# Interaction-tower kernel: turn blocks interleaved with the gram steps, half-table loads, a narrower gram stationary operand and a regrouped first MLP layer

A Trainium2 kernel in raw Bass, reviewed for correctness before it was run.

## The reference

~~~python
import numpy as np
import jax
import jax.numpy as jnp
def _softmax(x, axis=-1):
    return jax.nn.softmax(x, axis=axis)
def _gelu(x):
    return jax.nn.gelu(x, approximate=True)
def _silu(x):
    return jax.nn.silu(x)
def _sigmoid(x):
    return jax.nn.sigmoid(x)
def _layernorm(x, axis=-1, eps=1e-05):
    m = jnp.mean(x, axis=axis, keepdims=True)
    v = jnp.var(x, axis=axis, keepdims=True)
    return (x - m) / jnp.sqrt(v + eps)
def _scatter_add(tgt, idx, src, axis=0):
    return tgt.at[idx].add(src)
def _segment_sum(src, seg, n):
    return jax.ops.segment_sum(src, seg, n)
kernel_name = 'mk_dlrm_tower_d1_rec_r8_4fa472'
def setup_inputs(seed: int=0):
    np.random.seed(seed)
    _w = jnp.asarray
    def _rec_inputs():
        import jax
        import jax.numpy as jnp
        _tk = jax.random.key(seed)
        ids = jnp.stack([jax.random.randint(jax.random.fold_in(_tk, 200 + f), (512,), 0, v, jnp.int32) for f, v in enumerate([125000, 12500, 1000, 1250, 12500, 12500, 1250, 12500, 1250, 1000, 1000, 1000, 1000, 1000, 1000, 1250, 1000, 12500, 1250, 1000, 12500, 1000, 1250, 1000, 12500, 1000])], axis=1)
        tbl_0 = 0.05 * jax.random.normal(jax.random.fold_in(_tk, 500 + 0), (125000, 128), jnp.float32)
        tbl_1 = 0.05 * jax.random.normal(jax.random.fold_in(_tk, 500 + 1), (12500, 128), jnp.float32)
        tbl_2 = 0.05 * jax.random.normal(jax.random.fold_in(_tk, 500 + 2), (1000, 128), jnp.float32)
        tbl_3 = 0.05 * jax.random.normal(jax.random.fold_in(_tk, 500 + 3), (1250, 128), jnp.float32)
        tbl_4 = 0.05 * jax.random.normal(jax.random.fold_in(_tk, 500 + 4), (12500, 128), jnp.float32)
        tbl_5 = 0.05 * jax.random.normal(jax.random.fold_in(_tk, 500 + 5), (12500, 128), jnp.float32)
        tbl_6 = 0.05 * jax.random.normal(jax.random.fold_in(_tk, 500 + 6), (1250, 128), jnp.float32)
        tbl_7 = 0.05 * jax.random.normal(jax.random.fold_in(_tk, 500 + 7), (12500, 128), jnp.float32)
        tbl_8 = 0.05 * jax.random.normal(jax.random.fold_in(_tk, 500 + 8), (1250, 128), jnp.float32)
        tbl_9 = 0.05 * jax.random.normal(jax.random.fold_in(_tk, 500 + 9), (1000, 128), jnp.float32)
        tbl_10 = 0.05 * jax.random.normal(jax.random.fold_in(_tk, 500 + 10), (1000, 128), jnp.float32)
        tbl_11 = 0.05 * jax.random.normal(jax.random.fold_in(_tk, 500 + 11), (1000, 128), jnp.float32)
        tbl_12 = 0.05 * jax.random.normal(jax.random.fold_in(_tk, 500 + 12), (1000, 128), jnp.float32)
        tbl_13 = 0.05 * jax.random.normal(jax.random.fold_in(_tk, 500 + 13), (1000, 128), jnp.float32)
        tbl_14 = 0.05 * jax.random.normal(jax.random.fold_in(_tk, 500 + 14), (1000, 128), jnp.float32)
        tbl_15 = 0.05 * jax.random.normal(jax.random.fold_in(_tk, 500 + 15), (1250, 128), jnp.float32)
        tbl_16 = 0.05 * jax.random.normal(jax.random.fold_in(_tk, 500 + 16), (1000, 128), jnp.float32)
        tbl_17 = 0.05 * jax.random.normal(jax.random.fold_in(_tk, 500 + 17), (12500, 128), jnp.float32)
        tbl_18 = 0.05 * jax.random.normal(jax.random.fold_in(_tk, 500 + 18), (1250, 128), jnp.float32)
        tbl_19 = 0.05 * jax.random.normal(jax.random.fold_in(_tk, 500 + 19), (1000, 128), jnp.float32)
        tbl_20 = 0.05 * jax.random.normal(jax.random.fold_in(_tk, 500 + 20), (12500, 128), jnp.float32)
        tbl_21 = 0.05 * jax.random.normal(jax.random.fold_in(_tk, 500 + 21), (1000, 128), jnp.float32)
        tbl_22 = 0.05 * jax.random.normal(jax.random.fold_in(_tk, 500 + 22), (1250, 128), jnp.float32)
        tbl_23 = 0.05 * jax.random.normal(jax.random.fold_in(_tk, 500 + 23), (1000, 128), jnp.float32)
        tbl_24 = 0.05 * jax.random.normal(jax.random.fold_in(_tk, 500 + 24), (12500, 128), jnp.float32)
        tbl_25 = 0.05 * jax.random.normal(jax.random.fold_in(_tk, 500 + 25), (1000, 128), jnp.float32)
        _rk = jax.random.fold_in(_tk, 7)
        r_dense = -0.000520686 + 1.00062 * jax.random.normal(jax.random.fold_in(_rk, 101), (512, 128), jnp.float32)
        W_top1 = 0.0456912 * jax.random.normal(jax.random.fold_in(_tk, 801), (479, 512), jnp.float32)
        W_top2 = 0.0441942 * jax.random.normal(jax.random.fold_in(_tk, 802), (512, 256), jnp.float32)
        W_top3 = 0.0625 * jax.random.normal(jax.random.fold_in(_tk, 803), (256, 1), jnp.float32)
        b_top1 = jnp.zeros((512,), jnp.float32)
        b_top2 = jnp.zeros((256,), jnp.float32)
        return (r_dense, ids, tbl_0, tbl_1, tbl_2, tbl_3, tbl_4, tbl_5, tbl_6, tbl_7, tbl_8, tbl_9, tbl_10, tbl_11, tbl_12, tbl_13, tbl_14, tbl_15, tbl_16, tbl_17, tbl_18, tbl_19, tbl_20, tbl_21, tbl_22, tbl_23, tbl_24, tbl_25, W_top1, b_top1, W_top2, b_top2, W_top3)
    r_dense, ids, tbl_0, tbl_1, tbl_2, tbl_3, tbl_4, tbl_5, tbl_6, tbl_7, tbl_8, tbl_9, tbl_10, tbl_11, tbl_12, tbl_13, tbl_14, tbl_15, tbl_16, tbl_17, tbl_18, tbl_19, tbl_20, tbl_21, tbl_22, tbl_23, tbl_24, tbl_25, W_top1, b_top1, W_top2, b_top2, W_top3 = _rec_inputs()
    def _L0_rec_setup():
        import jax, jax.numpy as jnp
        import numpy as np
        B, NUM_EMBS, D = (2048, 26, 128)
        key = jax.random.key(seed)
        k1, k2 = jax.random.split(key)
        dense = jax.random.normal(k1, (B, D), dtype=jnp.float32)
        embs = jax.random.normal(k2, (B, NUM_EMBS, D), dtype=jnp.float32)
        return {'dense': dense, 'embs': embs}
    _L0_rec_all = _L0_rec_setup()
    _L0_rec_in = {k: v for k, v in _L0_rec_all.items() if k in ()}
    del _L0_rec_all
    return {'r_dense': r_dense, 'ids': ids, 'tbl_0': tbl_0, 'tbl_1': tbl_1, 'tbl_2': tbl_2, 'tbl_3': tbl_3, 'tbl_4': tbl_4, 'tbl_5': tbl_5, 'tbl_6': tbl_6, 'tbl_7': tbl_7, 'tbl_8': tbl_8, 'tbl_9': tbl_9, 'tbl_10': tbl_10, 'tbl_11': tbl_11, 'tbl_12': tbl_12, 'tbl_13': tbl_13, 'tbl_14': tbl_14, 'tbl_15': tbl_15, 'tbl_16': tbl_16, 'tbl_17': tbl_17, 'tbl_18': tbl_18, 'tbl_19': tbl_19, 'tbl_20': tbl_20, 'tbl_21': tbl_21, 'tbl_22': tbl_22, 'tbl_23': tbl_23, 'tbl_24': tbl_24, 'tbl_25': tbl_25, 'W_top1': W_top1, 'b_top1': b_top1, 'W_top2': W_top2, 'b_top2': b_top2, 'W_top3': W_top3}
def reference(r_dense, ids, tbl_0, tbl_1, tbl_2, tbl_3, tbl_4, tbl_5, tbl_6, tbl_7, tbl_8, tbl_9, tbl_10, tbl_11, tbl_12, tbl_13, tbl_14, tbl_15, tbl_16, tbl_17, tbl_18, tbl_19, tbl_20, tbl_21, tbl_22, tbl_23, tbl_24, tbl_25, W_top1, b_top1, W_top2, b_top2, W_top3):
    import jax
    import jax.numpy as jnp
    def _L0_rec_ref(dense, embs):
        import jax, jax.numpy as jnp
        import numpy as np
        B, NUM_EMBS, D = (2048, 26, 128)
        T = jnp.concatenate([dense[:, None, :], embs], axis=1)
        N = T.shape[1]
        Z = jnp.einsum('bnd,bmd->bnm', T, T)
        iu0, iu1 = jnp.triu_indices(N, k=1)
        return Z[:, iu0, iu1]
    e = jnp.stack([tbl_0[ids[:, 0]], tbl_1[ids[:, 1]], tbl_2[ids[:, 2]], tbl_3[ids[:, 3]], tbl_4[ids[:, 4]], tbl_5[ids[:, 5]], tbl_6[ids[:, 6]], tbl_7[ids[:, 7]], tbl_8[ids[:, 8]], tbl_9[ids[:, 9]], tbl_10[ids[:, 10]], tbl_11[ids[:, 11]], tbl_12[ids[:, 12]], tbl_13[ids[:, 13]], tbl_14[ids[:, 14]], tbl_15[ids[:, 15]], tbl_16[ids[:, 16]], tbl_17[ids[:, 17]], tbl_18[ids[:, 18]], tbl_19[ids[:, 19]], tbl_20[ids[:, 20]], tbl_21[ids[:, 21]], tbl_22[ids[:, 22]], tbl_23[ids[:, 23]], tbl_24[ids[:, 24]], tbl_25[ids[:, 25]]], axis=1)
    z = _L0_rec_ref(r_dense, e)
    z = z.reshape(z.shape[0], -1)
    h = jnp.concatenate([z, r_dense], axis=1)
    h = jnp.maximum(h @ W_top1 + b_top1, 0.0)
    h = jnp.maximum(h @ W_top2 + b_top2, 0.0)
    y = h @ W_top3
    return y
_drawn_inputs = setup_inputs
def setup_inputs(seed=0):
    import zlib
    import numpy as np
    out = dict(_drawn_inputs(seed))
    spreads = {'b_top1': (0.0, 0.1), 'b_top2': (0.0, 0.1)}
    factors = {}
    for name, (base, spread) in spreads.items():
        noise = np.random.default_rng([zlib.crc32(name.encode()), seed]).standard_normal(out[name].shape)
        drawn = base * np.exp(spread * noise) if base else spread * noise
        out[name] = jnp.asarray(drawn.astype(out[name].dtype))
    for name, factor in factors.items():
        out[name] = (out[name] * factor).astype(out[name].dtype)
    return out
~~~

## The kernel before

This version passed the check below.

~~~python
import concourse.bass as bass
from concourse import mybir
from contextlib import ExitStack
P = 128
BATCH = 512
TILES = BATCH // P
TABLES = 26
LOOKED_UP = [2, 9, 10, 11, 12, 13, 14, 16, 19, 21]
LOOKUP_ROWS = 1000
LOOKUP_CHUNKS = 8
LOOKUP_K = LOOKUP_ROWS // LOOKUP_CHUNKS
LOOKUP_SPRAY = 112
GATHERED = [f for f in range(TABLES) if f not in LOOKED_UP]
LOOKUPS = len(LOOKED_UP)
ITEM_TABLE = [None] + GATHERED + LOOKED_UP
ITEMS = len(ITEM_TABLE)
TURNED_ITEMS = 1 + len(GATHERED)
SLOT = 32
QUADS = P // SLOT
GROUPS = P // QUADS
ITEM_GROUP = 4
ITEM_GROUPS = -(-TURNED_ITEMS // ITEM_GROUP)
PARTNERS = ITEMS - 1
GROUPS_PER_BANK = 4
GRAM_BANKS = 2
GRAM_STEPS = GROUPS // (GROUPS_PER_BANK * GRAM_BANKS)
PAIR_COLS = 378
PAIR_CHUNKS = 3
PAIR_K = PAIR_COLS // PAIR_CHUNKS
H1, H2 = 512, 256
H1_CHUNKS, H2_CHUNKS = H1 // P, H2 // P
H1_HALF = H1_CHUNKS // 2
TABLE_BUFS = 3
SPLIT_BUFS = 2
LOOKUP_HALVES = 2
HALF_CHUNKS = LOOKUP_CHUNKS // LOOKUP_HALVES
WARM_UP = 14
LOOKUP = "lookup"
TURN = "turn"
GRAM = "gram"
PAIRS = "pairs"
LAYER1, LAYER2, SCORE = "layer1", "layer2", "score"
def step_order():
    early = [(TURN, (t, q)) for t in range(2) for q in range(ITEM_GROUPS)]
    order = []
    for k in range(LOOKUPS):
        order.append((LOOKUP, k))
        if k and early:
            order.append(early.pop(0))
    order += early
    order += [(GRAM, (0, s)) for s in range(GRAM_STEPS)]
    for t in range(1, TILES):
        if t >= 2:
            order += [(TURN, (t, q)) for q in range(ITEM_GROUPS)]
        between = {0: [], 1: [(PAIRS, t - 1)], 2: [(LAYER1, t - 1)], 3: [(LAYER2, t - 1), (SCORE, t - 1)]}
        if t == TILES - 1:
            between = {0: [], 1: [(PAIRS, t - 1)], 2: [], 3: [(LAYER1, t - 1), (LAYER2, t - 1), (SCORE, t - 1)]}
        for s in range(GRAM_STEPS):
            order.append((GRAM, (t, s)))
            order += between[s]
    return order + [(kind, TILES - 1) for kind in (PAIRS, LAYER1, LAYER2, SCORE)]
ORDER = step_order()
def block_owners():
    owners, counts = {}, {"act": 0, "dve": 0}
    first_gram = ORDER.index((GRAM, (0, 0)))
    for at, step in enumerate(ORDER):
        if step[0] not in (LOOKUP, TURN, PAIRS):
            continue
        late = step[0] == TURN and step[1][0] >= 2
        engine = "dve" if late and step[1][1] % 2 == 0 else "act"
        counts[engine] += 1
        bank = len(owners) % (BLOCK_BANKS if at < first_gram else 2)
        owners[step] = (len(owners), bank, engine, counts[engine])
    return owners
BLOCK_BANKS = 4
BLOCKS = block_owners()
def bank_before(step):
    number, bank, _, _ = BLOCKS[step]
    before = [s for s in BLOCKS if BLOCKS[s][0] < number and BLOCKS[s][1] == bank]
    return before[-1] if before else None
def pair_rectangles():
    return [
        (1, 28, 14, 0, 14, 14),
        (2, 14, 7, 0, 7, 7),
        (4, 7, 3, 0, 4, 3),
        (4, 7, 1, 0, 1, 1),
        (4, 7, 2, 0, 1, 2),
        (4, 7, 5, 3, 2, 2),
        (4, 7, 4, 3, 1, 1),
        (4, 7, 6, 5, 1, 1),
    ]
def pair_order():
    return [
        (g * apart + n0 + n, g * apart + m0 + m)
        for repeats, apart, m0, n0, ms, ns in pair_rectangles()
        for g in range(repeats)
        for m in range(ms)
        for n in range(ns)
    ]
def dlrm_tower(nc, ids, ids_by_table, dense, tables, w1_pairs, w1_dense, w2, small, out):
    f32 = mybir.dt.float32
    f32r = mybir.dt.float32r
    i32 = mybir.dt.int32
    u32 = mybir.dt.uint32
    ALU = mybir.AluOpType
    ACT = mybir.ActivationFunctionType
    with ExitStack() as ctx:
        def sb(name, shape, dt=f32):
            return ctx.enter_context(nc.sbuf_tensor(name, shape, dt))
        def ps(name, shape):
            return ctx.enter_context(nc.psum_tensor(name, shape, f32))
        def sem(name):
            return ctx.enter_context(nc.semaphore(name))
        index = sb("index", [P, TILES, TABLES], u32)
        rows = sb("rows", [P, TILES, TURNED_ITEMS, P])
        wanted = sb("wanted", [P, TABLE_BUFS, BATCH], i32)
        table = sb("table", [P, TABLE_BUFS, LOOKUP_CHUNKS, P])
        table_hi = sb("table_hi", [P, SPLIT_BUFS, LOOKUP_CHUNKS, P], f32r)
        table_lo = sb("table_lo", [P, SPLIT_BUFS, LOOKUP_CHUNKS, P], f32r)
        one_hot = sb("one_hot", [P, 2, LOOKUP_CHUNKS, BATCH], f32r)
        minus_first_row = sb("minus_first_row", [P, 1])
        wanted_chunk = sb("wanted_chunk", [P, 2, BATCH])
        ident = sb("ident", [P, P])
        zeros = sb("zeros", [P, P])
        items_t = sb("items_t", [P, TILES, GROUPS, QUADS, SLOT])
        dense_t = sb("dense_t", [P, TILES, P])
        pair_by_n = sb("pair_by_n", [P, 2, ITEMS, GROUPS])
        pair_by_b = sb("pair_by_b", [P, 36 * SLOT])
        pairs = sb("pairs", [P, 2, PAIR_COLS])
        pairs_t = sb("pairs_t", [PAIR_K, PAIR_CHUNKS, P])
        h1_t = sb("h1_t", [P, H1_CHUNKS, P])
        h2_t = sb("h2_t", [P, H2_CHUNKS, P])
        y = sb("y", [P, TILES])
        w1p = sb("w1p", [PAIR_K, PAIR_CHUNKS, H1])
        w1d = sb("w1d", [P, H1])
        w2s = sb("w2s", [P, H1_CHUNKS, H2])
        smalls = sb("smalls", [P, H1_CHUNKS + 2 * H2_CHUNKS])
        b1 = smalls[:, 0:H1_CHUNKS]
        b2 = smalls[:, H1_CHUNKS:H1_CHUNKS + H2_CHUNKS]
        w3 = smalls[:, H1_CHUNKS + H2_CHUNKS:H1_CHUNKS + 2 * H2_CHUNKS]
        blocks = [ps(f"block{i}", [P, ITEM_GROUP, P]) for i in range(BLOCK_BANKS)]
        gram = [ps(f"gram{i}", [P, GRAM_BANKS, 512]) for i in range(2)]
        mlp = blocks[2:4]
        ids_in = sem("ids_in")
        dense_in = sem("dense_in")
        wanted_in = [sem(f"wanted_in{k}") for k in range(LOOKUPS)]
        table_in = [sem(f"table_in{k}") for k in range(LOOKUPS)]
        numbered = sem("numbered")
        hi_done = sem("hi_done")
        lo_done = sem("lo_done")
        chunk_done = sem("chunk_done")
        one_hot_done = sem("one_hot_done")
        w1_in = sem("w1_in")
        w2_in = sem("w2_in")
        small_in = sem("small_in")
        rows_in = [[sem(f"rows_in{t}_{q}") for q in range(ITEM_GROUPS)] for t in range(TILES)]
        ident_zero = sem("ident_zero")
        ident_done = sem("ident_done")
        pads_done = sem("pads_done")
        block_done = sem("block_done")
        block_moved = {"act": sem("block_moved_act"), "dve": sem("block_moved_dve")}
        gram_done = sem("gram_done")
        gram_moved_dve = sem("gram_moved_dve")
        gram_moved_act = sem("gram_moved_act")
        pairs_by_sample = sem("pairs_by_sample")
        pairs_packed = sem("pairs_packed")
        h1_done = sem("h1_done")
        h1_moved = [sem("h1_moved_act"), sem("h1_moved_dve")]
        h2_done = sem("h2_done")
        h2_moved = [sem("h2_moved_act"), sem("h2_moved_dve")]
        y_done = sem("y_done")
        y_moved = sem("y_moved")
        out_done = sem("out_done")
        def group_items(q):
            return range(ITEM_GROUP * q, min(ITEM_GROUP * (q + 1), TURNED_ITEMS))
        block = ctx.enter_context(nc.Block())
        @block.sync
        def _(sp):
            for k, f in enumerate(LOOKED_UP):
                if k >= TABLE_BUFS:
                    sp.wait_ge(chunk_done, k - TABLE_BUFS + 1)
                    sp.wait_ge(hi_done, LOOKUP_HALVES * (k - TABLE_BUFS + 1))
                    sp.wait_ge(lo_done, LOOKUP_HALVES * (k - TABLE_BUFS + 1))
                src = tables[f].rearrange("(k c) d -> k c d", c=LOOKUP_CHUNKS)
                sp.dma_start(table[0:LOOKUP_SPRAY, k % TABLE_BUFS, :, :], src[0:LOOKUP_SPRAY]).then_inc(table_in[k], 16)
                sp.dma_start(table[LOOKUP_SPRAY:LOOKUP_K, k % TABLE_BUFS, :, :], src[LOOKUP_SPRAY:]).then_inc(table_in[k], 16)
                sp.dma_start(wanted[:, k % TABLE_BUFS, :], ids_by_table[f:f + 1, :].to_broadcast([P, BATCH])).then_inc(wanted_in[k], 16)
                if k == 0:
                    sp.dma_start(rows[:, :, 0, :], dense.rearrange("(p t) d -> p t d", t=TILES)).then_inc(dense_in, 16)
            sp.dma_start(w1p[:, :, :], w1_pairs.rearrange("(c k) n -> k c n", k=PAIR_K)).then_inc(w1_in, 16)
            sp.dma_start(w1d[:, :], w1_dense).then_inc(w1_in, 16)
            sp.dma_start(w2s[:, :, :], w2.rearrange("(c k) n -> k c n", k=P)).then_inc(w2_in, 16)
            sp.dma_start(smalls[:, :], small).then_inc(small_in, 16)
            sp.wait_ge(y_moved, TILES)
            sp.dma_start(out.rearrange("(p t) o -> p (t o)", t=TILES), y[:, :]).then_inc(out_done, 16)
            sp.wait_ge(out_done, 16)
        @block.gpsimd
        def _(pool):
            nc.gpsimd.memset(zeros[:, :], 0.0)
            nc.gpsimd.memset(ident[:, :], 0.0).then_inc(ident_zero, 1)
            pool.wait_ge(ident_zero, 1)
            nc.gpsimd.affine_select(out=ident[:, :], in_=ident[:, :], compare_op=ALU.not_equal, fill=1.0, base=0,
                                    pattern=[[-1, P]], channel_multiplier=1).then_inc(ident_done, 1)
            nc.gpsimd.iota(minus_first_row[:, :], pattern=[[0, 1]], base=0, channel_multiplier=-LOOKUP_CHUNKS,
                           allow_small_or_imprecise_dtypes=True).then_inc(numbered, 1)
            pool.wait_ge(ids_in, 16)
            for t in range(TILES):
                for q in range(ITEM_GROUPS):
                    for i in group_items(q):
                        if i == 0:
                            continue
                        pool.indirect_dma_start(
                            rows[:, t, i, :], None, tables[ITEM_TABLE[i]][:, :],
                            bass.IndirectOffsetOnAxis(ap=index[:, t, ITEM_TABLE[i]:ITEM_TABLE[i] + 1], axis=0),
                        ).then_inc(rows_in[t][q], 16)
        @block.tensor
        def _(pe):
            def bank_free(step):
                before = bank_before(step)
                if before:
                    _, _, engine, count = BLOCKS[before]
                    pe.wait_ge(block_moved[engine], count)
                return blocks[BLOCKS[step][1]]
            def lookup(k):
                out_d = bank_free((LOOKUP, k))[:, :, :].rearrange("d i b -> d (i b)")
                for h in range(LOOKUP_HALVES):
                    for part, part_done in ((table_hi, hi_done), (table_lo, lo_done)):
                        pe.wait_ge(part_done, LOOKUP_HALVES * k + h + 1)
                        for c in range(HALF_CHUNKS * h, HALF_CHUNKS * (h + 1)):
                            if part is table_hi:
                                pe.wait_ge(one_hot_done, LOOKUP_CHUNKS * k + c + 1)
                            last = nc.tensor.matmul(out_d, part[0:LOOKUP_K, k % SPLIT_BUFS, c, :], one_hot[0:LOOKUP_K, k % 2, c, :],
                                                    start=(part is table_hi and c == 0),
                                                    stop=(part is table_lo and c == LOOKUP_CHUNKS - 1))
                last.then_inc(block_done, 1)
            def turn(t, q):
                gathered = len([i for i in group_items(q) if i > 0])
                bank = bank_free((TURN, (t, q)))
                pe.wait_ge(rows_in[t][q], 16 * gathered)
                if t == 0 and q == 0:
                    pe.wait_ge(ident_done, 1)
                    pe.wait_ge(dense_in, 16)
                for k, i in enumerate(group_items(q)):
                    last = nc.tensor.transpose(bank[:, k, :], rows[:, t, i, :], ident[:, :])
                last.then_inc(block_done, 1)
            def products(t, s):
                if s == 0:
                    needed = [(TURN, (t, q)) for q in range(ITEM_GROUPS)] + [(LOOKUP, k) for k in range(LOOKUPS)]
                    for name in ("act", "dve"):
                        counts = [BLOCKS[x][3] for x in needed if BLOCKS[x][2] == name]
                        if counts:
                            pe.wait_ge(block_moved[name], max(counts))
                    if t == 0:
                        pe.wait_ge(pads_done, 1)
                step = GRAM_STEPS * t + s
                if step >= 2:
                    pe.wait_ge(gram_moved_dve, step - 1)
                    pe.wait_ge(gram_moved_act, step - 1)
                cols = QUADS * PARTNERS
                for bank in range(GRAM_BANKS):
                    for k in range(GROUPS_PER_BANK):
                        samples = items_t[:, t, (s * GRAM_BANKS + bank) * GROUPS_PER_BANK + k, :, :]
                        last = nc.tensor.matmul(gram[step % 2][:, bank, cols * k:cols * (k + 1)],
                                                samples.rearrange("d j i -> d (j i)"), samples[:, :, 1:ITEMS],
                                                start=True, stop=True)
                last.then_inc(gram_done, 1)
            def turn_pairs(t):
                bank = bank_free((PAIRS, t))
                pe.wait_ge(pairs_packed, t + 1)
                for c in range(PAIR_CHUNKS):
                    last = nc.tensor.transpose(bank[0:PAIR_K, c, :], pairs[:, t % 2, PAIR_K * c:PAIR_K * (c + 1)], ident[:, :])
                last.then_inc(block_done, 1)
            def layer1(t):
                if t == 0:
                    pe.wait_ge(w1_in, 32)
                for j in range(H1_CHUNKS):
                    cols = slice(P * j, P * (j + 1))
                    side, k = j // H1_HALF, j % H1_HALF
                    if t > 0 and k == 0:
                        pe.wait_ge(*[(h2_moved[0], t), (y_moved, t)][side])
                    nc.tensor.matmul(mlp[side][:, k, :], w1d[:, cols], dense_t[:, t, :], start=True, stop=False)
                    if j == 0:
                        _, _, engine, count = BLOCKS[(PAIRS, t)]
                        pe.wait_ge(block_moved[engine], count)
                    for c in range(PAIR_CHUNKS):
                        last = nc.tensor.matmul(mlp[side][:, k, :], w1p[:, c, cols], pairs_t[:, c, :],
                                                start=False, stop=(c == PAIR_CHUNKS - 1))
                    if k == H1_HALF - 1:
                        last.then_inc(h1_done, 1)
            def layer2(t):
                if t == 0:
                    pe.wait_ge(w2_in, 16)
                pe.wait_ge(h1_moved[0], H1_HALF * (t + 1))
                for j in range(H2_CHUNKS):
                    for c in range(H1_CHUNKS):
                        if j == 0 and c >= H1_HALF:
                            pe.wait_ge(h1_moved[1], H1_HALF * t + c - H1_HALF + 1)
                        last = nc.tensor.matmul(mlp[j][:, 0, :], w2s[:, c, P * j:P * (j + 1)], h1_t[:, c, :],
                                                start=(c == 0), stop=(c == H1_CHUNKS - 1))
                    last.then_inc(h2_done, 1)
            def score(t):
                if t == 0:
                    pe.wait_ge(small_in, 16)
                for c in range(H2_CHUNKS):
                    pe.wait_ge(h2_moved[1 - c], t + 1)
                    last = nc.tensor.matmul(mlp[1][:, 1, 0:1], h2_t[:, 1 - c, :], w3[:, 1 - c:2 - c],
                                            start=(c == 0), stop=(c == H2_CHUNKS - 1))
                last.then_inc(y_done, 1)
            pe.wait_ge(ident_zero, 1)
            for _ in range(WARM_UP):
                nc.tensor.matmul(gram[0][:, 0, 0:P], zeros[:, :], zeros[:, :], start=True, stop=True)
            do = {LOOKUP: lookup, PAIRS: turn_pairs, LAYER1: layer1, LAYER2: layer2, SCORE: score}
            for kind, which in ORDER:
                if kind == TURN:
                    turn(*which)
                elif kind == GRAM:
                    products(*which)
                else:
                    do[kind](which)
        def looked_up_views(k):
            src = blocks[BLOCKS[(LOOKUP, k)][1]][:, :, :].rearrange("d i b -> d (i b)").rearrange("d (j g t) -> d j g t", j=QUADS, t=TILES)
            return items_t[:, :, :, :, TURNED_ITEMS + k].rearrange("d t g j -> d j g t"), src
        def turned_views(t, q):
            lo, hi = group_items(q)[0], group_items(q)[-1] + 1
            src = blocks[BLOCKS[(TURN, (t, q))][1]][:, 0:hi - lo, :].rearrange("d i (j g) -> d i j g", j=QUADS)
            return items_t[:, t, :, :, lo:hi].rearrange("d g j i -> d i j g"), src
        def gram_views(t, s, j):
            cols = QUADS * PARTNERS
            part = slice(SLOT * j, SLOT * (j + 1))
            src = gram[(GRAM_STEPS * t + s) % 2][part, :, 0:GROUPS_PER_BANK * cols]
            src = src.rearrange("n b (k j m) -> n b k j m", j=QUADS, m=PARTNERS)[:, :, :, j, :]
            per_step = GRAM_BANKS * GROUPS_PER_BANK
            dst = pair_by_n[part, t % 2, 0:PARTNERS, per_step * s:per_step * (s + 1)]
            dst = dst.rearrange("n m (b k) -> n b k m", k=GROUPS_PER_BANK)
            return dst, src
        @block.vector
        def _(dve):
            def one_hot_of(k):
                if k >= 2:
                    dve.wait_ge(block_done, BLOCKS[(LOOKUP, k - 2)][0] + 1)
                for c in range(LOOKUP_CHUNKS):
                    if c % HALF_CHUNKS == 1:
                        half = slice(c - 1, c - 1 + HALF_CHUNKS)
                        dve.wait_ge(table_in[k], 32)
                        dve.wait_ge(hi_done, LOOKUP_HALVES * k + c // HALF_CHUNKS + 1)
                        nc.vector.tensor_tensor(table_lo[0:LOOKUP_K, k % SPLIT_BUFS, half, :], table[0:LOOKUP_K, k % TABLE_BUFS, half, :],
                                                table_hi[0:LOOKUP_K, k % SPLIT_BUFS, half, :].bitcast(f32), ALU.subtract).then_inc(lo_done, 1)
                    if c == 0:
                        dve.wait_ge(chunk_done, k + 1)
                    nc.vector.tensor_scalar(one_hot[0:LOOKUP_K, k % 2, c, :], wanted_chunk[0:LOOKUP_K, k % 2, :],
                                            float(c), None, ALU.is_equal).then_inc(one_hot_done, 1)
            def turned_block(t, q):
                if BLOCKS[(TURN, (t, q))][2] != "dve":
                    return
                dve.wait_ge(block_done, BLOCKS[(TURN, (t, q))][0] + 1)
                dst, src = turned_views(t, q)
                if q == 0:
                    nc.vector.tensor_copy(dense_t[:, t, :], blocks[BLOCKS[(TURN, (t, q))][1]][:, 0, :])
                nc.vector.tensor_copy(dst, src).then_inc(block_moved["dve"], 1)
            def unload(t, s):
                dve.wait_ge(gram_done, GRAM_STEPS * t + s + 1)
                for j in range(0, 2):
                    last = nc.vector.tensor_copy(*gram_views(t, s, j))
                last.then_inc(gram_moved_dve, 1)
                if s == GRAM_STEPS - 1:
                    pack(t)
            def pack(t):
                dve.wait_ge(gram_moved_dve, GRAM_STEPS * (t + 1))
                dve.wait_ge(gram_moved_act, GRAM_STEPS * (t + 1))
                nc.vector.transpose(pair_by_b[:, 0:ITEMS * SLOT],
                                    pair_by_n[:, t % 2, :, :].rearrange("n m g -> n (m g)")).then_inc(pairs_by_sample, 1)
                dve.wait_ge(pairs_by_sample, t + 1)
                if t >= 2:
                    dve.wait_ge(block_done, BLOCKS[(PAIRS, t - 2)][0] + 1)
                at = 0
                for repeats, apart, m0, n0, ms, ns in pair_rectangles():
                    first, stride = SLOT * (m0 - 1) + n0, apart * (SLOT + 1)
                    src = pair_by_b[:, first:first + repeats * stride] if repeats > 1 else pair_by_b[:, first:first + SLOT * ms]
                    src = src.rearrange("b (g x) -> b g x", g=repeats)[:, :, 0:min(SLOT * ms, src.shape[1] // repeats)]
                    src = src.rearrange("b g (m n) -> b g m n", m=ms)[:, :, :, 0:ns]
                    size = repeats * ms * ns
                    dst = pairs[:, t % 2, at:at + size].rearrange("b (g m n) -> b g m n", g=repeats, m=ms)
                    last = nc.vector.tensor_copy(dst, src)
                    at += size
                last.then_inc(pairs_packed, 1)
            def layer1(t):
                if t == 0:
                    dve.wait_ge(small_in, 16)
                dve.wait_ge(h1_done, 2 * t + 2)
                for j in range(H1_HALF, H1_CHUNKS):
                    nc.vector.tensor_scalar(h1_t[:, j, :], mlp[1][:, j - H1_HALF, :], b1[:, j:j + 1], 0.0, ALU.add, ALU.max).then_inc(h1_moved[1], 1)
            def layer2(t):
                dve.wait_ge(h2_done, H2_CHUNKS * t + 2)
                nc.vector.tensor_scalar(h2_t[:, 1, :], mlp[1][:, 0, :], b2[:, 1:2], 0.0, ALU.add, ALU.max).then_inc(h2_moved[1], 1)
            def score(t):
                dve.wait_ge(y_done, t + 1)
                nc.vector.tensor_copy(y[:, t:t + 1], mlp[1][:, 1, 0:1]).then_inc(y_moved, 1)
            nc.vector.memset(items_t[:, :, :, :, ITEMS:SLOT].rearrange("d t g j i -> d (t g j) i"), 0.0).then_inc(pads_done, 1)
            nc.vector.memset(pair_by_n[:, :, PARTNERS, :], 0.0)
            do = {LOOKUP: one_hot_of, LAYER1: layer1, LAYER2: layer2, SCORE: score}
            for kind, which in ORDER:
                if kind == TURN:
                    turned_block(*which)
                elif kind == GRAM:
                    unload(*which)
                elif kind in do:
                    do[kind](which)
        @block.scalar
        def _(act):
            def upper_part(k):
                if k >= SPLIT_BUFS:
                    act.wait_ge(block_done, BLOCKS[(LOOKUP, k - SPLIT_BUFS)][0] + 1)
                if k == 0:
                    act.wait_ge(numbered, 1)
                act.wait_ge(wanted_in[k], 16)
                nc.scalar.activation(wanted_chunk[0:LOOKUP_K, k % 2, :], wanted[0:LOOKUP_K, k % TABLE_BUFS, :], ACT.Identity,
                                     bias=minus_first_row[0:LOOKUP_K, :]).then_inc(chunk_done, 1)
                act.wait_ge(table_in[k], 32)
                for h in range(LOOKUP_HALVES):
                    half = slice(HALF_CHUNKS * h, HALF_CHUNKS * (h + 1))
                    nc.scalar.copy(table_hi[0:LOOKUP_K, k % SPLIT_BUFS, half, :], table[0:LOOKUP_K, k % TABLE_BUFS, half, :]).then_inc(hi_done, 1)
            def looked_up_block(k):
                if k + 1 < LOOKUPS:
                    upper_part(k + 1)
                act.wait_ge(block_done, BLOCKS[(LOOKUP, k)][0] + 1)
                nc.scalar.copy(*looked_up_views(k)).then_inc(block_moved["act"], 1)
            def turned_block(t, q):
                if BLOCKS[(TURN, (t, q))][2] != "act":
                    return
                act.wait_ge(block_done, BLOCKS[(TURN, (t, q))][0] + 1)
                if q == 0:
                    nc.scalar.copy(dense_t[:, t, :], blocks[BLOCKS[(TURN, (t, q))][1]][:, 0, :])
                nc.scalar.copy(*turned_views(t, q)).then_inc(block_moved["act"], 1)
            def unload(t, s):
                if t >= 2 and s == 0:
                    act.wait_ge(pairs_by_sample, t - 1)
                act.wait_ge(gram_done, GRAM_STEPS * t + s + 1)
                for j in range(2, QUADS):
                    last = nc.scalar.copy(*gram_views(t, s, j))
                last.then_inc(gram_moved_act, 1)
            def turned_pairs(t):
                number, bank, _, _ = BLOCKS[(PAIRS, t)]
                act.wait_ge(block_done, number + 1)
                nc.scalar.copy(pairs_t[:, :, :], blocks[bank][0:PAIR_K, 0:PAIR_CHUNKS, :]).then_inc(block_moved["act"], 1)
            def layer1(t):
                if t == 0:
                    act.wait_ge(small_in, 16)
                act.wait_ge(h1_done, 2 * t + 1)
                for j in range(H1_HALF):
                    nc.scalar.activation(h1_t[:, j, :], mlp[0][:, j, :], ACT.Relu, bias=b1[:, j:j + 1]).then_inc(h1_moved[0], 1)
            def layer2(t):
                act.wait_ge(h2_done, H2_CHUNKS * t + 1)
                nc.scalar.activation(h2_t[:, 0, :], mlp[0][:, 0, :], ACT.Relu, bias=b2[:, 0:1]).then_inc(h2_moved[0], 1)
            act.dma_start(index[:, :, :], ids.rearrange("(p t) f -> p t f", t=TILES).bitcast(u32)).then_inc(ids_in, 16)
            upper_part(0)
            do = {LOOKUP: looked_up_block, PAIRS: turned_pairs, LAYER1: layer1, LAYER2: layer2}
            for kind, which in ORDER:
                if kind == TURN:
                    turned_block(*which)
                elif kind == GRAM:
                    unload(*which)
                elif kind in do:
                    do[kind](which)
def kernel(**inputs):
    import numpy as np
    import concourse.bacc as bacc
    from concourse import mybir
    from concourse.bass_utils import run_bass_kernel_spmd as run
    nc = bacc.Bacc("TRN2", target_bir_lowering=False, num_devices=1)
    arrays = {}
    def put(name, a):
        arrays[name] = a = np.ascontiguousarray(a)
        return nc.dram_tensor(name, a.shape, mybir.dt.from_np(a.dtype), kind="ExternalInput").ap()
    w1 = np.asarray(inputs["W_top1"])
    order = pair_order()
    w1_pairs = np.zeros((PAIR_COLS, H1), w1.dtype)
    for row, (n, m) in enumerate(order):
        if m < ITEMS:
            n, m = sorted(0 if ITEM_TABLE[i] is None else ITEM_TABLE[i] + 1 for i in (n, m))
            w1_pairs[row] = w1[n * ITEMS - n * (n + 1) // 2 + m - n - 1]
    n_pairs = ITEMS * (ITEMS - 1) // 2
    small = np.concatenate([
        np.asarray(inputs["b_top1"]).reshape(H1_CHUNKS, P).T,
        np.asarray(inputs["b_top2"]).reshape(H2_CHUNKS, P).T,
        np.asarray(inputs["W_top3"]).reshape(H2_CHUNKS, P).T,
    ], axis=1)
    ids = np.asarray(inputs["ids"])
    args = [put("ids", ids), put("ids_by_table", ids.T), put("dense", inputs["r_dense"])]
    tables = [put(f"tbl_{f}", inputs[f"tbl_{f}"]) for f in range(TABLES)]
    args += [tables, put("w1_pairs", w1_pairs), put("w1_dense", w1[n_pairs:]), put("w2", inputs["W_top2"]), put("small", small)]
    out = nc.dram_tensor("y_out", (BATCH, 1), mybir.dt.float32, kind="ExternalOutput").ap()
    dlrm_tower(nc, *args, out)
    r = run(nc, [arrays], core_ids=[0])
    return r.results[0]["y_out"]
~~~

## The change

The change aims to keep TensorE fed. The transposes of the next batch tile are spread between the gram steps of the current one, and the MLP steps of the previous tile are spread the same way. Each looked-up table arrives in two halves with a semaphore each, so the split into high and low parts can begin on the first half, and the first id row is loaded from the ScalarE queue. The gram matmul drops the last six stationary columns, whose output rows are cleared once instead. Layer 1 issues all its dense products before it waits for the transposed pairs, with one accumulation group per PSUM bank.

~~~diff
--- before.py
+++ after.py
@@ -20,8 +20,9 @@
 GROUPS = P // QUADS
 ITEM_GROUP = 4
 ITEM_GROUPS = -(-TURNED_ITEMS // ITEM_GROUP)
 PARTNERS = ITEMS - 1
+STATIONARY = (QUADS - 1) * SLOT + ITEMS - 1
 GROUPS_PER_BANK = 4
 GRAM_BANKS = 2
 GRAM_STEPS = GROUPS // (GROUPS_PER_BANK * GRAM_BANKS)
 PAIR_COLS = 378
@@ -49,16 +50,16 @@
             order.append(early.pop(0))
     order += early
     order += [(GRAM, (0, s)) for s in range(GRAM_STEPS)]
     for t in range(1, TILES):
-        if t >= 2:
-            order += [(TURN, (t, q)) for q in range(ITEM_GROUPS)]
-        between = {0: [], 1: [(PAIRS, t - 1)], 2: [(LAYER1, t - 1)], 3: [(LAYER2, t - 1), (SCORE, t - 1)]}
+        turns = [(TURN, (t + 1, q)) for q in range(ITEM_GROUPS)] if t + 1 < TILES else []
+        layers = [[(PAIRS, t - 1)], [(LAYER1, t - 1)], [(LAYER2, t - 1)], [(SCORE, t - 1)]]
         if t == TILES - 1:
-            between = {0: [], 1: [(PAIRS, t - 1)], 2: [], 3: [(LAYER1, t - 1), (LAYER2, t - 1), (SCORE, t - 1)]}
+            layers = [[(PAIRS, t - 1)], [], [], [(LAYER1, t - 1), (LAYER2, t - 1), (SCORE, t - 1)]]
         for s in range(GRAM_STEPS):
-            order.append((GRAM, (t, s)))
-            order += between[s]
+            order += [(GRAM, (t, s))] + turns[:1] + layers[s]
+            turns = turns[1:]
+        order += turns
     return order + [(kind, TILES - 1) for kind in (PAIRS, LAYER1, LAYER2, SCORE)]
 ORDER = step_order()
 def block_owners():
     owners, counts = {}, {"act": 0, "dve": 0}
@@ -143,9 +144,9 @@
         mlp = blocks[2:4]
         ids_in = sem("ids_in")
         dense_in = sem("dense_in")
         wanted_in = [sem(f"wanted_in{k}") for k in range(LOOKUPS)]
-        table_in = [sem(f"table_in{k}") for k in range(LOOKUPS)]
+        table_in = [[sem(f"table_in{k}_{h}") for h in range(LOOKUP_HALVES)] for k in range(LOOKUPS)]
         numbered = sem("numbered")
         hi_done = sem("hi_done")
         lo_done = sem("lo_done")
         chunk_done = sem("chunk_done")
@@ -156,8 +157,9 @@
         rows_in = [[sem(f"rows_in{t}_{q}") for q in range(ITEM_GROUPS)] for t in range(TILES)]
         ident_zero = sem("ident_zero")
         ident_done = sem("ident_done")
         pads_done = sem("pads_done")
+        pairs_cleared = sem("pairs_cleared")
         block_done = sem("block_done")
         block_moved = {"act": sem("block_moved_act"), "dve": sem("block_moved_dve")}
         gram_done = sem("gram_done")
         gram_moved_dve = sem("gram_moved_dve")
@@ -181,11 +183,14 @@
                     sp.wait_ge(chunk_done, k - TABLE_BUFS + 1)
                     sp.wait_ge(hi_done, LOOKUP_HALVES * (k - TABLE_BUFS + 1))
                     sp.wait_ge(lo_done, LOOKUP_HALVES * (k - TABLE_BUFS + 1))
                 src = tables[f].rearrange("(k c) d -> k c d", c=LOOKUP_CHUNKS)
-                sp.dma_start(table[0:LOOKUP_SPRAY, k % TABLE_BUFS, :, :], src[0:LOOKUP_SPRAY]).then_inc(table_in[k], 16)
-                sp.dma_start(table[LOOKUP_SPRAY:LOOKUP_K, k % TABLE_BUFS, :, :], src[LOOKUP_SPRAY:]).then_inc(table_in[k], 16)
-                sp.dma_start(wanted[:, k % TABLE_BUFS, :], ids_by_table[f:f + 1, :].to_broadcast([P, BATCH])).then_inc(wanted_in[k], 16)
+                for h in range(LOOKUP_HALVES):
+                    half = slice(HALF_CHUNKS * h, HALF_CHUNKS * (h + 1))
+                    for part in (slice(0, LOOKUP_SPRAY), slice(LOOKUP_SPRAY, LOOKUP_K)):
+                        sp.dma_start(table[part, k % TABLE_BUFS, half, :], src[part, half, :]).then_inc(table_in[k][h], 16)
+                if k >= 1:
+                    sp.dma_start(wanted[:, k % TABLE_BUFS, :], ids_by_table[f:f + 1, :].to_broadcast([P, BATCH])).then_inc(wanted_in[k], 16)
                 if k == 0:
                     sp.dma_start(rows[:, :, 0, :], dense.rearrange("(p t) d -> p t d", t=TILES)).then_inc(dense_in, 16)
             sp.dma_start(w1p[:, :, :], w1_pairs.rearrange("(c k) n -> k c n", k=PAIR_K)).then_inc(w1_in, 16)
             sp.dma_start(w1d[:, :], w1_dense).then_inc(w1_in, 16)
@@ -259,10 +264,10 @@
                 cols = QUADS * PARTNERS
                 for bank in range(GRAM_BANKS):
                     for k in range(GROUPS_PER_BANK):
                         samples = items_t[:, t, (s * GRAM_BANKS + bank) * GROUPS_PER_BANK + k, :, :]
-                        last = nc.tensor.matmul(gram[step % 2][:, bank, cols * k:cols * (k + 1)],
-                                                samples.rearrange("d j i -> d (j i)"), samples[:, :, 1:ITEMS],
+                        last = nc.tensor.matmul(gram[step % 2][0:STATIONARY, bank, cols * k:cols * (k + 1)],
+                                                samples.rearrange("d j i -> d (j i)")[:, 0:STATIONARY], samples[:, :, 1:ITEMS],
                                                 start=True, stop=True)
                 last.then_inc(gram_done, 1)
             def turn_pairs(t):
                 bank = bank_free((PAIRS, t))
@@ -272,22 +277,23 @@
                 last.then_inc(block_done, 1)
             def layer1(t):
                 if t == 0:
                     pe.wait_ge(w1_in, 32)
-                for j in range(H1_CHUNKS):
-                    cols = slice(P * j, P * (j + 1))
-                    side, k = j // H1_HALF, j % H1_HALF
-                    if t > 0 and k == 0:
+                for side in range(2):
+                    if t > 0:
                         pe.wait_ge(*[(h2_moved[0], t), (y_moved, t)][side])
-                    nc.tensor.matmul(mlp[side][:, k, :], w1d[:, cols], dense_t[:, t, :], start=True, stop=False)
-                    if j == 0:
-                        _, _, engine, count = BLOCKS[(PAIRS, t)]
-                        pe.wait_ge(block_moved[engine], count)
-                    for c in range(PAIR_CHUNKS):
-                        last = nc.tensor.matmul(mlp[side][:, k, :], w1p[:, c, cols], pairs_t[:, c, :],
-                                                start=False, stop=(c == PAIR_CHUNKS - 1))
-                    if k == H1_HALF - 1:
-                        last.then_inc(h1_done, 1)
+                    for k in range(H1_HALF):
+                        j = side * H1_HALF + k
+                        nc.tensor.matmul(mlp[side][:, k, :], w1d[:, P * j:P * (j + 1)], dense_t[:, t, :], start=(k == 0), stop=False)
+                _, _, engine, count = BLOCKS[(PAIRS, t)]
+                pe.wait_ge(block_moved[engine], count)
+                for side in range(2):
+                    for k in range(H1_HALF):
+                        j = side * H1_HALF + k
+                        for c in range(PAIR_CHUNKS):
+                            last = nc.tensor.matmul(mlp[side][:, k, :], w1p[:, c, P * j:P * (j + 1)], pairs_t[:, c, :], start=False,
+                                                    stop=(k == H1_HALF - 1 and c == PAIR_CHUNKS - 1))
+                    last.then_inc(h1_done, 1)
             def layer2(t):
                 if t == 0:
                     pe.wait_ge(w2_in, 16)
                 pe.wait_ge(h1_moved[0], H1_HALF * (t + 1))
@@ -325,9 +331,9 @@
             src = blocks[BLOCKS[(TURN, (t, q))][1]][:, 0:hi - lo, :].rearrange("d i (j g) -> d i j g", j=QUADS)
             return items_t[:, t, :, :, lo:hi].rearrange("d g j i -> d i j g"), src
         def gram_views(t, s, j):
             cols = QUADS * PARTNERS
-            part = slice(SLOT * j, SLOT * (j + 1))
+            part = slice(SLOT * j, min(SLOT * (j + 1), STATIONARY))
             src = gram[(GRAM_STEPS * t + s) % 2][part, :, 0:GROUPS_PER_BANK * cols]
             src = src.rearrange("n b (k j m) -> n b k j m", j=QUADS, m=PARTNERS)[:, :, :, j, :]
             per_step = GRAM_BANKS * GROUPS_PER_BANK
             dst = pair_by_n[part, t % 2, 0:PARTNERS, per_step * s:per_step * (s + 1)]
@@ -340,9 +346,9 @@
                     dve.wait_ge(block_done, BLOCKS[(LOOKUP, k - 2)][0] + 1)
                 for c in range(LOOKUP_CHUNKS):
                     if c % HALF_CHUNKS == 1:
                         half = slice(c - 1, c - 1 + HALF_CHUNKS)
-                        dve.wait_ge(table_in[k], 32)
+                        dve.wait_ge(table_in[k][c // HALF_CHUNKS], 32)
                         dve.wait_ge(hi_done, LOOKUP_HALVES * k + c // HALF_CHUNKS + 1)
                         nc.vector.tensor_tensor(table_lo[0:LOOKUP_K, k % SPLIT_BUFS, half, :], table[0:LOOKUP_K, k % TABLE_BUFS, half, :],
                                                 table_hi[0:LOOKUP_K, k % SPLIT_BUFS, half, :].bitcast(f32), ALU.subtract).then_inc(lo_done, 1)
                     if c == 0:
@@ -395,9 +401,10 @@
             def score(t):
                 dve.wait_ge(y_done, t + 1)
                 nc.vector.tensor_copy(y[:, t:t + 1], mlp[1][:, 1, 0:1]).then_inc(y_moved, 1)
             nc.vector.memset(items_t[:, :, :, :, ITEMS:SLOT].rearrange("d t g j i -> d (t g j) i"), 0.0).then_inc(pads_done, 1)
-            nc.vector.memset(pair_by_n[:, :, PARTNERS, :], 0.0)
+            nc.vector.memset(pair_by_n[0:P - SLOT, :, PARTNERS, :], 0.0)
+            nc.vector.memset(pair_by_n[P - SLOT:P, :, :, :].rearrange("n a m g -> n (a m g)"), 0.0).then_inc(pairs_cleared, 1)
             do = {LOOKUP: one_hot_of, LAYER1: layer1, LAYER2: layer2, SCORE: score}
             for kind, which in ORDER:
                 if kind == TURN:
                     turned_block(*which)
@@ -414,10 +421,10 @@
                     act.wait_ge(numbered, 1)
                 act.wait_ge(wanted_in[k], 16)
                 nc.scalar.activation(wanted_chunk[0:LOOKUP_K, k % 2, :], wanted[0:LOOKUP_K, k % TABLE_BUFS, :], ACT.Identity,
                                      bias=minus_first_row[0:LOOKUP_K, :]).then_inc(chunk_done, 1)
-                act.wait_ge(table_in[k], 32)
                 for h in range(LOOKUP_HALVES):
+                    act.wait_ge(table_in[k][h], 32)
                     half = slice(HALF_CHUNKS * h, HALF_CHUNKS * (h + 1))
                     nc.scalar.copy(table_hi[0:LOOKUP_K, k % SPLIT_BUFS, half, :], table[0:LOOKUP_K, k % TABLE_BUFS, half, :]).then_inc(hi_done, 1)
             def looked_up_block(k):
                 if k + 1 < LOOKUPS:
@@ -431,8 +438,10 @@
                 if q == 0:
                     nc.scalar.copy(dense_t[:, t, :], blocks[BLOCKS[(TURN, (t, q))][1]][:, 0, :])
                 nc.scalar.copy(*turned_views(t, q)).then_inc(block_moved["act"], 1)
             def unload(t, s):
+                if t == 0 and s == 0:
+                    act.wait_ge(pairs_cleared, 1)
                 if t >= 2 and s == 0:
                     act.wait_ge(pairs_by_sample, t - 1)
                 act.wait_ge(gram_done, GRAM_STEPS * t + s + 1)
                 for j in range(2, QUADS):
@@ -451,8 +460,9 @@
             def layer2(t):
                 act.wait_ge(h2_done, H2_CHUNKS * t + 1)
                 nc.scalar.activation(h2_t[:, 0, :], mlp[0][:, 0, :], ACT.Relu, bias=b2[:, 0:1]).then_inc(h2_moved[0], 1)
             act.dma_start(index[:, :, :], ids.rearrange("(p t) f -> p t f", t=TILES).bitcast(u32)).then_inc(ids_in, 16)
+            act.dma_start(wanted[:, 0, :], ids_by_table[LOOKED_UP[0]:LOOKED_UP[0] + 1, :].to_broadcast([P, BATCH])).then_inc(wanted_in[0], 16)
             upper_part(0)
             do = {LOOKUP: looked_up_block, PAIRS: turned_pairs, LAYER1: layer1, LAYER2: layer2}
             for kind, which in ORDER:
                 if kind == TURN:
~~~

## The check

The check is the build for the chip, then a run in the instruction-level simulator with its race detector on. The run must end, and the outputs must be finite and agree with the reference within bounds. The ways it can end:

A. it passes
B. a data race: two accesses to the same memory (SBUF, PSUM or DRAM) that nothing orders, a PSUM bank conflict among them
C. a semaphore race: a wait that different increments can meet, or an increment or clear that is not ordered with a wait and can change what the wait sees
D. deadlock or hang: instructions wait on each other for ever, whether the build finds the cycle, the simulator stops, or the run times out
E. NaN or inf turns up in an output or on the way
F. wrong values: finite, but they differ from the reference by more than the check allows
G. a read of memory that was never written or still holds another tile's data, or an access out of bounds
H. the build refuses the kernel: no space, an operand or instruction that the hardware rules do not allow, or a check of the builder such as low-precision accumulation
I. the chip stops the program with an error

## The review, before the run

**Layer 1 accumulation (least trusted).** Both halves `k` of `mlp[side]` share one 2 KiB bank, and their groups are now open together.
- Only the first dense matmul has `start=(k == 0)`. The Trainium skill's PSUM page says such a matmul clears the written-bits of the whole bank over the quadrants it writes, here all four.
- The `k=1` dense matmul then finds clear bits in columns 128–255 and overwrites. The six pair matmuls per side add onto set bits. A `start` on `k=1` would have wiped the bits of `k=0`; the code avoids that.
- `stop` falls on the last matmul of each bank, before `h1_done`. The remaining doubt is a group check finer than a bank.

**MLP bank reuse.**
- `mlp[0]` is rewritten after `h2_moved[0] >= t`, and `mlp[1]` after `y_moved >= t`. These are the last ScalarE and VectorE reads of the previous trip.
- For `t=0`, banks 2 and 3 last held blocks 18 and 19. `products(1,0)` already waited for `block_moved["act"] >= 20`.
- `h1_done` still rises twice per tile, side 0 first. This matches the waits `2*t+1` and `2*t+2`.

**Block numbering under the new order.** Twenty blocks precede the first gram.
- TURN(2,0) is 20 in bank 0, PAIRS 0 is 21 in bank 1, and TURN(2,1..4) are 22–25 alternating. TURN(3,0) is 26, PAIRS 1 is 27, TURN(3,1..4) are 28–31, and PAIRS 2 and 3 are 32 and 33.
- `bank_before` uses the real bank. TURN(2,0) waits for block 16, PAIRS 0 for block 17, TURN(2,2) for PAIRS 0 (act 21), and PAIRS 1 for TURN(2,4) (dve 3).
- The fifth turn is kept by `order += turns`, so it precedes `products(t+1,0)`. The gram waits are act 23 / dve 3 for t=2 and act 26 / dve 6 for t=3.

**Deadlock.** All three compute engines walk the same `ORDER`, and every wait names an earlier step or a producer at the same step. For example, `pack(t)` needs ScalarE's unload at the same gram step, which needs only PE and earlier work. Gram step 6 needs five unloads, all done before VectorE blocks in LAYER1 0.

**Turn writes beside gram reads.** `items_t` and `dense_t` are written at index `t+1` while PE reads grams at `t` and dense products at `t-1`, so the slices are disjoint. `pairs_t` for PAIRS t is rewritten only after a PE transpose that follows LAYER1 t-1.

**STATIONARY = 122.**
- Partition 96+i holds item i of the last quadrant, so items 0–25 remain. The output is `[122, 104]`, the stationary `[128, 122]` and the moving operand `[128, 4, 26]`.
- The only rectangle entry that uses n=26 is (26, 27), a pad with a zero weight row.
- `gram_views` stops at partition 122, so no unwritten PSUM is read.

**pair_by_n initialisation.**
- Partitions 0–95 get row `PARTNERS` cleared. Partitions 96–127 are cleared in both buffers, so 122–127 reach the transpose as zeros.
- ScalarE overwrites 96–121 only after `act.wait_ge(pairs_cleared, 1)`. Its quadrant 64–95 touches rows 0–25, disjoint from the other memset.
- Reuse is held by `pairs_by_sample >= t - 1`, as before.

**Half-table loads.**
- Each `table_in[k][h]` receives two increments of 16, and both readers wait for the full 32.
- VectorE's `c // HALF_CHUNKS` gives 0 at c=1 and 1 at c=5, matching slices 0:4 and 4:8.
- SP refills slot k%3 only after `chunk_done`, `hi_done` and `lo_done` cover table k-3.

**wanted[0].** It is issued once, on the ScalarE queue. SP skips k=0, so `wanted_in[0]` gets exactly 16. SP's refill at k=3 waits for `chunk_done >= 1`.

**Space and numerics.** There are about 81 named semaphores against the 256 on the core, of which some are reserved. PSUM stays at eight banks and the SBUF tensors are unchanged. Each layer 1 sum keeps its order: dense, then chunks 0–2.

Chances: A 88%, B 3%, C 1%, D 1%, E 1%, F 2%, G 1%, H 3%, I 0%.

Forecast: A

## The result

The version passed the check.

## Which parts matter

Each of these was run through the same check:

- the change without its part at lines 276 to 329 (from `for j in range(H1_CHUNKS):`) of the kernel before: read memory that it had not written, or went out of bounds ("RuntimeError: Attempt to read data for psum tensor gram0 (id: 5) accessed memory that's partially uninitialized")

## Why

**Narrower gram output.** This is the only place a run decides. `STATIONARY` is 3 × 32 + 27 − 1 = 122, so the gram matmul writes only `gram[step % 2][0:STATIONARY, ...]`. The reader was narrowed to match by `part = slice(SLOT * j, min(SLOT * (j + 1), STATIONARY))`, so the copy for j=3 covers partitions 96–121.

The run without lines 276 to 329 restores the old slice and stops at "Attempt to read data for psum tensor gram0 (id: 5) accessed memory that's partially uninitialized". "Partially" fits the code. The matmuls fill 122 partitions, and the warm-up loop fills all 128 partitions of `gram[0][:, 0, 0:P]`, which is 128 columns of one bank. The other columns of partitions 122–127 in `gram0` were never written.

**Rows no longer copied.** The transpose in `pack` reads all 128 partitions of `pair_by_n`. Partitions 122–127 get data only from `memset(pair_by_n[P - SLOT:P, :, :, :]...)`, which covers both buffers. A memset of row `PARTNERS` alone would leave rows 0–25 of those partitions unwritten (not run).

The one rectangle entry for item 26 as the lower member is (26, 27). It reads the cleared row 26, and its weight row is zero. Dropping stationary column 122 therefore loses no real pair.

ScalarE writes partitions 96–121 after `act.wait_ge(pairs_cleared, 1)`. A longer chain through `one_hot_done`, TensorE and `gram_done` also runs from later VectorE work to that copy. Whether the race check would accept that chain alone is not run.

**Layer 1.** Two 128-column ranges of one bank now accumulate with both groups open. `start=(k == 0)` clears the written-bits once. The k=1 dense product finds clear bits and overwrites, and all pair products add. The Trainium skill's PSUM page describes exactly this idiom: the start flag only on the first matmul in the bank, with the groups on disjoint columns.

With `start=True` on k=1 as well, the bits of k=0 would be cleared. On the chip, by the PSUM page's rule, its first pair product would then overwrite the dense term, giving finite wrong values (not run). The leave-out run also restores the old layer 1, but it fails at `gram0`, so it says nothing about this part.

The banks are free in time. `h2_moved[0] >= t` and `y_moved >= t` follow the last reads of trip t−1. For t=0, `products(1,0)` has waited for act count 20, which covers the blocks in banks 2 and 3.

**New step order.** There are five turns and four gram steps, so `order += turns` places the fifth. Without it, the lookup `BLOCKS[x]` in `products` would raise a missing-key error at build (not run). `bank_before` is computed from the new order, so each reuse waits for the actual previous holder. For example, TURN(2,2) is block 23 and waits for PAIRS 0, block 21, at act count 21.

**Half loads.** `table_in[k][h]` gets two increments of 16, and each reader waits for 32. ScalarE waits per half inside its loop. If it waited only on half 0, its second copy for table 0 would be unordered with the load (not run).

**`wanted[0]`.** It is loaded once, because SP skips it with `if k >= 1`. SP refills that slot at k=3 only after `chunk_done >= 1`.

**Not settled.** Apart from the gram slice, these points rest on reading the code and on the single pass. No run separates the layer 1 regrouping, the order, the half loads or `pairs_cleared`.

## On a chip

A simulator pass leaves open whether the shared-bank accumulation in `layer1`, and VectorE and ScalarE reading different quadrants of one gram bank at once, behave the same on silicon. The Trainium skill's PSUM page reports trn2 measurements that support both, but no chip run of this kernel is shown, and nothing shown gives its speed there.

## The review in hindsight

The forecast was right. The step the extra run confirms is "`gram_views` stops at partition 122, so no unwritten PSUM is read." With that line put back to its old form, and the old layer 1 with it, the simulator refuses a read of `gram0` as partially uninitialized.

The layer 1 step was also worked out from the accumulation rule rather than assumed. It followed which matmul clears the bits, what the k=1 product finds, and what a second `start` would do. The pass closes the doubt it left about a finer group check, for this check at least.

One small imbalance is real. Layer 1 was named the least trusted place, while the reader's slice in `gram_views` got one sentence. The review did not look at what the warm-up matmuls had already written on partitions 122–127. That would have shown how the read fails if only the matmul's output is narrowed: part of the region is written and the rest is not.

## What to carry to other kernels

When a matmul's output is narrowed, find every reader of that PSUM tensor and narrow it by the same constant; the run with the old reader slice stopped on an uninitialized read. Then follow the rows that are no longer copied to the next full-width reader, and see that something writes them, in every buffer, before that read. When several accumulation groups are open at once in the same PSUM bank and the same 32-partition quadrants, only the first matmul issued there may carry the start flag, and the groups must use disjoint columns.
